# First version of the residual projection with per-sequence LoRA: split float32r matmuls, five engine programs with hand-placed semaphores, prologue and two-tile loop

A Trainium2 kernel in raw Bass, reviewed for correctness before it was run.

## The reference

~~~python
import numpy as np
import jax
import jax.numpy as jnp
def _softmax(x, axis=-1):
    return jax.nn.softmax(x, axis=axis)
def _gelu(x):
    return jax.nn.gelu(x, approximate=True)
def _silu(x):
    return jax.nn.silu(x)
def _sigmoid(x):
    return jax.nn.sigmoid(x)
def _layernorm(x, axis=-1, eps=1e-05):
    m = jnp.mean(x, axis=axis, keepdims=True)
    v = jnp.var(x, axis=axis, keepdims=True)
    return (x - m) / jnp.sqrt(v + eps)
def _scatter_add(tgt, idx, src, axis=0):
    return tgt.at[idx].add(src)
def _segment_sum(src, seg, n):
    return jax.ops.segment_sum(src, seg, n)
kernel_name = 'mk_cond_resid_d1_seqx_r4_be2393'
def setup_inputs(seed: int=0):
    np.random.seed(seed)
    _w = jnp.asarray
    def _rec_inputs():
        import jax
        import jax.numpy as jnp
        _rk = jax.random.key(seed)
        x = -0.000125 + 0.9999 * jax.random.normal(jax.random.fold_in(_rk, 1), (128, 64, 1024), jnp.float32)
        _lenS = 64 - jax.random.randint(jax.random.fold_in(_rk, 7), (128,), 0, max(1, 64 // 4) + 1, jnp.int32)
        _lenS2 = 64 - jax.random.randint(jax.random.fold_in(_rk, 8), (128,), 0, max(1, 64 // 4) + 1, jnp.int32)
        itok_B_6_15 = jax.random.randint(jax.random.fold_in(_rk, 11), (128,), 6, 16, jnp.int32)
        return (x, itok_B_6_15)
    x, itok_B_6_15 = _rec_inputs()
    def _L0_cond_setup():
        import jax, jax.numpy as jnp
        import numpy as np
        B, S, D_IN, D_OUT = (4, 512, 1024, 1024)
        RANK, MAX_LORAS = (16, 32)
        key = jax.random.key(seed)
        ks = jax.random.split(key, 6)
        x = jax.random.normal(ks[0], (B, S, D_IN), dtype=jnp.float32)
        adapter_ids = jax.random.randint(ks[1], (B,), 0, MAX_LORAS)
        base_weight = jax.random.normal(ks[2], (D_OUT, D_IN), dtype=jnp.float32) * D_IN ** (-0.5)
        base_bias = jax.random.normal(ks[3], (D_OUT,), dtype=jnp.float32) * 0.01
        lora_A_w = jax.random.normal(ks[4], (MAX_LORAS, RANK, D_IN), dtype=jnp.float32) * D_IN ** (-0.5)
        lora_B_w = jax.random.normal(ks[5], (MAX_LORAS, D_OUT, RANK), dtype=jnp.float32) * RANK ** (-0.5)
        return {'x': x, 'adapter_ids': adapter_ids, 'base_weight': base_weight, 'base_bias': base_bias, 'lora_A_w': lora_A_w, 'lora_B_w': lora_B_w}
    _L0_cond_all = _L0_cond_setup()
    _L0_cond_in = {k: v for k, v in _L0_cond_all.items() if k in ('base_weight', 'base_bias', 'lora_A_w', 'lora_B_w')}
    del _L0_cond_all
    return {'x': x, 'itok_B_6_15': itok_B_6_15, 'L0_cond_base_weight': _L0_cond_in['base_weight'], 'L0_cond_base_bias': _L0_cond_in['base_bias'], 'L0_cond_lora_A_w': _L0_cond_in['lora_A_w'], 'L0_cond_lora_B_w': _L0_cond_in['lora_B_w']}
def reference(x, itok_B_6_15, L0_cond_base_weight, L0_cond_base_bias, L0_cond_lora_A_w, L0_cond_lora_B_w):
    import jax
    import jax.numpy as jnp
    def _L0_cond_ref(x, adapter_ids, base_weight, base_bias, lora_A_w, lora_B_w):
        import jax, jax.numpy as jnp
        import numpy as np
        B, S, D_IN, D_OUT = (4, 512, 1024, 1024)
        RANK, MAX_LORAS = (16, 32)
        result = jnp.einsum('bsd,od->bso', x, base_weight) + base_bias
        A = lora_A_w[adapter_ids]
        Bw = lora_B_w[adapter_ids]
        h = jnp.einsum('bsd,brd->bsr', x, A)
        lora_out = jnp.einsum('bsr,bor->bso', h, Bw)
        result = result + lora_out
        return result.astype(x.dtype)
    x = x + _L0_cond_ref(x, itok_B_6_15, L0_cond_base_weight, L0_cond_base_bias, L0_cond_lora_A_w, L0_cond_lora_B_w)
    return x
_drawn_inputs = setup_inputs
def setup_inputs(seed=0):
    import zlib
    import numpy as np
    out = dict(_drawn_inputs(seed))
    spreads = {}
    factors = {'L0_cond_base_bias': 8.0}
    for name, (base, spread) in spreads.items():
        noise = np.random.default_rng([zlib.crc32(name.encode()), seed]).standard_normal(out[name].shape)
        drawn = base * np.exp(spread * noise) if base else spread * noise
        out[name] = jnp.asarray(drawn.astype(out[name].dtype))
    for name, factor in factors.items():
        out[name] = (out[name] * factor).astype(out[name].dtype)
    return out
~~~

## The kernel

A first version; none has passed the check yet.

The kernel computes x + x·Wᵀ + bias + LoRA for 64 tiles of 128 tokens, two sequences per tile. The residual is folded into the weight by adding an identity. Rows, weights and adapters are turned with 32×32 Vector transposes, and each operand is split into a high and a low float32r part so that three fast products give near-fp32 accuracy. A software pipeline over two slots overlaps the loads, turns, splits, base product, LoRA product and store. The prologue overlaps weight preparation with the first two tiles.

~~~python
from contextlib import ExitStack
import concourse.bass as bass
from concourse import mybir
P = 128
Q = 32
BANK = 512
ALU = mybir.AluOpType
F32 = mybir.dt.float32
F32R = mybir.dt.float32r
I32 = mybir.dt.int32
AX_X = mybir.AxisListType.X
def lora_residual(nc, x, ids, weight, bias, lora_a, lora_b, out):
    NSEQ, S, D = x.shape
    DOUT = weight.shape[0]
    NADAPT, R, _ = lora_a.shape
    NQ = P // Q
    DQ = D // NQ
    KT = DQ // Q
    SPT = P // S
    TILES = NSEQ // SPT
    XB = P // Q
    ROWS = P + SPT * R
    NW = DOUT // P
    NB = DOUT // BANK
    OPT = DOUT // Q
    assert SPT * R == Q and TILES % 2 == 0 and D == DOUT and OPT == Q
    x_rows = x.rearrange("n s d -> (n s) d")
    out_rows = out.rearrange("n s d -> (n s) d")
    with ExitStack() as ctx:
        def sb(name, shape, dt=F32):
            return ctx.enter_context(nc.sbuf_tensor(name, shape, dt))
        def psum(name, shape):
            return ctx.enter_context(nc.psum_tensor(name, shape, F32))
        def sem(name):
            return ctx.enter_context(nc.semaphore(name))
        w_raw = sb("w_raw", [P, NW, XB, DQ])
        w_turned = sb("w_turned", [P, 2, KT, P])
        w_high = sb("w_high", [P, KT, DOUT], F32R)
        w_low = sb("w_low", [P, KT, DOUT], F32R)
        rows_raw = sb("rows_raw", [P, 2, XB + 1, DQ])
        turned = sb("turned", [P, KT, ROWS])
        split = sb("split", [P, 2, 2, KT, ROWS], F32R)
        b_raw = sb("b_raw", [Q, 2, SPT, OPT * R])
        b_turned = sb("b_turned", [Q, DOUT])
        b_moving = sb("b_moving", [P, DOUT], F32R)
        b_high_copy = sb("b_high_copy", [Q, DOUT], F32R)
        h_sum = sb("h_sum", [P, Q])
        h_split = sb("h_split", [P, 3, Q], F32R)
        h_stat = sb("h_stat", [P, P], F32R)
        ident = sb("ident", [P, P])
        ident32 = sb("ident32", [P, Q])
        bias_all = sb("bias_all", [P, DOUT])
        result = sb("result", [P, 2, DOUT])
        ids_in = sb("ids_in", [1, NSEQ], I32)
        ids_f = sb("ids_f", [1, NSEQ])
        ids_neg = sb("ids_neg", [1, NSEQ])
        ids_ok = sb("ids_ok", [1, NSEQ], I32)
        acc = [[psum(f"acc{b}{n}", [P, BANK]) for n in range(NB)] for b in range(2)]
        h_acc = [psum(f"h_acc{b}", [P, BANK]) for b in range(2)]
        h_turned = psum("h_turned", [P, BANK])
        ids_landed = sem("ids_landed")
        bias_landed = sem("bias_landed")
        w_landed = [sem(f"w_landed{i}") for i in range(NW)]
        rows_landed = [sem(f"rows_landed{b}") for b in range(2)]
        b_landed = [sem(f"b_landed{b}") for b in range(2)]
        stored = [sem(f"stored{b}") for b in range(2)]
        zeroed = sem("zeroed")
        ident_ready = sem("ident_ready")
        ids_step = sem("ids_step")
        w_plus_i = sem("w_plus_i")
        w_is_turned = sem("w_is_turned")
        w_high_ready = sem("w_high_ready")
        w_ready = sem("w_ready")
        rows_turned = sem("rows_turned")
        high_ready = sem("high_ready")
        split_ready = sem("split_ready")
        base_done = sem("base_done")
        h_summed = sem("h_summed")
        h_high_ready = sem("h_high_ready")
        h_split_ready = sem("h_split_ready")
        h_is_turned = sem("h_is_turned")
        h_stat_ready = sem("h_stat_ready")
        b_is_turned = sem("b_is_turned")
        b_high_ready = sem("b_high_ready")
        b_ready = sem("b_ready")
        lora_done = sem("lora_done")
        result_ready = sem("result_ready")
        X_DMAS = NQ + NQ * SPT
        def steps(one_step):
            def run(eng):
                with eng.Fori(1, TILES // 2 - 1) as pair:
                    one_step(2 * pair, 0, pair, True)
                    one_step(2 * pair + 1, 1, pair, True)
                one_step(TILES - 2, 0, TILES // 2 - 1, False)
                one_step(TILES - 1, 1, TILES // 2 - 1, False)
            return run
        block = ctx.enter_context(nc.Block())
        @block.sync
        def _(sp):
            def adapter(t, s):
                return sp.value_load(ids_ok[0:1, bass.ds(SPT * t + s, 1)], min_val=0, max_val=NADAPT - 1)
            def load_tokens(t, b):
                for q in range(NQ):
                    sp.dma_start(
                        rows_raw[Q * q:Q * q + Q, b, 0:XB, :],
                        x_rows[bass.ds(P * t, P), DQ * q:DQ * q + DQ].rearrange("(k p) c -> p k c", p=Q),
                    ).then_inc(rows_landed[b], 16)
            def load_a(t, b):
                for s in range(SPT):
                    a = adapter(t, s)
                    for q in range(NQ):
                        sp.dma_start(
                            rows_raw[Q * q + R * s:Q * q + R * s + R, b, XB, :],
                            lora_a[bass.ds(a, 1), :, DQ * q:DQ * q + DQ].rearrange("a r c -> (a r) c"),
                        ).then_inc(rows_landed[b], 16)
            def load_b(t, b):
                for s in range(SPT):
                    a = adapter(t, s)
                    sp.dma_start(
                        b_raw[:, b, s, :],
                        lora_b[bass.ds(a, 1)].rearrange("a (p o) r -> (a p) (o r)", p=Q),
                    ).then_inc(b_landed[b], 16)
            def store(t, b):
                sp.wait_ge(result_ready, t + 1)
                sp.dma_start(out_rows[bass.ds(P * t, P), :], result[:, b, :]).then_inc(stored[b], 16)
            sp.dma_start(ids_in[:, :], ids.rearrange("(a n) -> a n", a=1)).then_inc(ids_landed, 16)
            load_tokens(0, 0)
            load_tokens(1, 1)
            sp.wait_ge(ids_step, 4)
            load_a(0, 0)
            load_a(1, 1)
            load_b(0, 0)
            load_b(1, 1)
            sp.dma_start(bias_all[:, :], bias.rearrange("(a n) -> a n", a=1).partition_broadcast(P)
                         if False else bias.rearrange("(a n) -> a n", a=1).to_broadcast([P, DOUT])
                         ).then_inc(bias_landed, 16)
            for t in range(2):
                sp.wait_ge(rows_turned, t + 1)
                load_tokens(t + 2, t)
                load_a(t + 2, t)
            store(0, 0)
            def step(t, b, pair, full):
                if full:
                    sp.wait_ge(rows_turned, t + 1)
                    load_tokens(t + 2, b)
                    load_a(t + 2, b)
                sp.wait_ge(b_is_turned, t - 1)
                load_b(t, b)
                store(t - 1, 1 - b)
            steps(step)(sp)
            store(TILES - 1, 1)
            for b in range(2):
                sp.wait_ge(stored[b], 16 * (TILES // 2))
        @block.gpsimd
        def _(pool):
            for tile in (ident, ident32):
                nc.gpsimd.memset(tile[:, :], 0.0).then_inc(zeroed, 1)
            pool.wait_ge(zeroed, 2)
            nc.gpsimd.affine_select(out=ident[:, :], in_=ident[:, :], compare_op=ALU.not_equal, fill=1.0,
                                    base=0, pattern=[[-1, P]], channel_multiplier=1).then_inc(ident_ready, 1)
            for q in range(NQ):
                nc.gpsimd.affine_select(out=ident32[:, :], in_=ident32[:, :], compare_op=ALU.not_equal,
                                        fill=1.0, base=-Q * q, pattern=[[-1, Q]],
                                        channel_multiplier=1).then_inc(ident_ready, 1)
                pool.wait_ge(ident_ready, q + 2)
        @block.scalar
        def _(act):
            def high_rows(t, b):
                act.wait_ge(rows_turned, t + 1)
                if not isinstance(t, int) or t >= 2:
                    act.wait_ge(base_done, t - 1)
                nc.scalar.copy(split[:, b, 0], turned[:, :, :]).then_inc(high_ready, 1)
            def high_b(t):
                act.wait_ge(b_is_turned, t + 1)
                if not isinstance(t, int) or t >= 1:
                    act.wait_ge(lora_done, t)
                nc.scalar.copy(b_moving[0:Q, :], b_turned[:, :])
                nc.scalar.copy(b_moving[Q:2 * Q, :], b_turned[:, :]).then_inc(b_high_ready, 1)
            def copy_h(t):
                act.wait_ge(h_is_turned, t + 1)
                nc.scalar.copy(h_stat[0:3 * Q, :], h_turned[0:3 * Q, 0:P]).then_inc(h_stat_ready, 1)
            def high_w(i):
                act.wait_ge(w_is_turned, i + 1)
                nc.scalar.copy(w_high[:, :, P * i:P * i + P], w_turned[:, i % 2]).then_inc(w_high_ready, 1)
            for i in range(NW):
                for q in range(NQ):
                    act.dma_start(
                        w_raw[Q * q:Q * q + Q, i],
                        weight[P * i:P * i + P, DQ * q:DQ * q + DQ].rearrange("(k p) c -> p k c", p=Q),
                    ).then_inc(w_landed[i], 16)
            high_w(0)
            high_rows(0, 0)
            high_w(1)
            high_rows(1, 1)
            high_w(2)
            high_w(3)
            copy_h(0)
            high_b(0)
            for i in range(4, NW):
                high_w(i)
            high_rows(2, 0)
            high_b(1)
            def step(t, b, pair, full):
                if full:
                    high_rows(t + 1, 1 - b)
                elif t == TILES - 2:
                    high_rows(t + 1, 1 - b)
                copy_h(t - 1)
                high_b(t)
            steps(step)(act)
            copy_h(TILES - 1)
        @block.tensor
        def _(pe):
            def h_products(t, b, k):
                nc.tensor.matmul(h_acc[b][:, 0:2 * Q], split[:, b, 0, k, 0:P], split[:, b, :, k, P:ROWS],
                                 start=(k == 0), stop=False, skip_group_check=True)
            def h_products_low(t, b, k):
                nc.tensor.matmul(h_acc[b][:, 0:Q], split[:, b, 1, k, 0:P], split[:, b, 0, k, P:ROWS],
                                 start=False, stop=(k == KT - 1), skip_group_check=True)
            def turn_h(t):
                pe.wait_ge(h_split_ready, t + 1)
                nc.tensor.transpose(h_turned[0:3 * Q, 0:P], h_split[:, :, :].bitcast(F32).rearrange("p a c -> p (a c)"),
                                    ident[:, :]).then_inc(h_is_turned, 1)
            def lora(t, b):
                pe.wait_ge(h_stat_ready, t + 1)
                pe.wait_ge(b_ready, t + 1)
                for n in range(NB):
                    mm = nc.tensor.matmul(acc[b][n][:, :], h_stat[0:3 * Q, :], b_moving[0:3 * Q, BANK * n:BANK * n + BANK],
                                          start=False, stop=True, skip_group_check=True)
                mm.then_inc(lora_done, 1)
            pe.wait_ge(ident_ready, 1)
            def panel(i, t):
                n, o = P * i // BANK, P * i % BANK
                for k in range(KT):
                    for lhs, w in ((0, w_high), (0, w_low), (1, w_high)):
                        mm = nc.tensor.matmul(acc[t][n][:, o:o + P], split[:, t, lhs, k, 0:P],
                                              w[:, k, P * i:P * i + P],
                                              start=(o == 0 and k == 0 and lhs == 0 and w is w_high),
                                              stop=False, skip_group_check=True)
                return mm
            for t in range(2):
                pe.wait_ge(split_ready, t + 1)
                for k in range(KT):
                    h_products(t, t, k)
                    h_products_low(t, t, k)
                mm = None
            for i in range(NW - 2):
                pe.wait_ge(w_ready, i + 1)
                panel(i, 0)
                panel(i, 1)
            pe.wait_ge(w_ready, NW)
            panel(NW - 2, 0)
            panel(NW - 1, 0).then_inc(base_done, 1)
            turn_h(0)
            panel(NW - 2, 1)
            lora(0, 0)
            panel(NW - 1, 1).then_inc(base_done, 1)
            def step(t, b, pair, full):
                pe.wait_ge(split_ready, t + 1)
                pe.wait_ge(result_ready, t - 1)
                for k in range(KT):
                    for n in range(NB):
                        nc.tensor.matmul(acc[b][n][:, :], split[:, b, 0, k, 0:P], w_high[:, k, BANK * n:BANK * n + BANK],
                                         start=(k == 0), stop=False, skip_group_check=True)
                        nc.tensor.matmul(acc[b][n][:, :], split[:, b, 0, k, 0:P], w_low[:, k, BANK * n:BANK * n + BANK],
                                         start=False, stop=False, skip_group_check=True)
                    h_products(t, b, k)
                    h_products_low(t, b, k)
                    for n in range(NB):
                        mm = nc.tensor.matmul(acc[b][n][:, :], split[:, b, 1, k, 0:P], w_high[:, k, BANK * n:BANK * n + BANK],
                                              start=False, stop=False, skip_group_check=True)
                    if k == KT - 1:
                        mm.then_inc(base_done, 1)
                    if k == 2:
                        turn_h(t - 1)
                    if k == 4:
                        lora(t - 1, 1 - b)
            steps(step)(pe)
            turn_h(TILES - 1)
            lora(TILES - 1, 1)
        @block.vector
        def _(dve):
            def turn_rows(t, b, landed):
                dve.wait_ge(rows_landed[b], 16 * X_DMAS * landed)
                if not isinstance(t, int) or t >= 1:
                    dve.wait_ge(high_ready, t)
                nc.vector.transpose(
                    turned[:, :, :].rearrange("p j (k c) -> p k j c", c=Q),
                    rows_raw[:, b].rearrange("p k (j c) -> p k j c", c=Q),
                ).then_inc(rows_turned, 1)
            def low_rows(t, b):
                dve.wait_ge(high_ready, t + 1)
                nc.vector.tensor_tensor(split[:, b, 1], turned[:, :, :], split[:, b, 0].bitcast(F32),
                                        ALU.subtract).then_inc(split_ready, 1)
            def sum_h(t, b):
                dve.wait_ge(base_done, t + 1)
                if not isinstance(t, int) or t >= 1:
                    dve.wait_ge(h_is_turned, t)
                for s in range(SPT):
                    nc.vector.tensor_reduce(
                        h_sum[S * s:S * s + S, R * s:R * s + R],
                        h_acc[b][S * s:S * s + S, 0:2 * Q].rearrange("p (a c) -> p c a", a=2)[:, R * s:R * s + R, :],
                        AX_X, ALU.add).then_inc(h_summed, 1)
                dve.wait_ge(h_summed, SPT * (t + 1))
                nc.vector.tensor_copy(h_split[:, 0, :], h_sum[:, :])
                nc.vector.tensor_copy(h_split[:, 2, :], h_sum[:, :]).then_inc(h_high_ready, 1)
                dve.wait_ge(h_high_ready, t + 1)
                nc.vector.tensor_tensor(h_split[:, 1, :], h_sum[:, :], h_split[:, 0, :].bitcast(F32),
                                        ALU.subtract).then_inc(h_split_ready, 1)
            def turn_b(t, b, landed):
                dve.wait_ge(b_landed[b], 16 * SPT * landed)
                if not isinstance(t, int) or t >= 1:
                    dve.wait_ge(b_ready, t)
                nc.vector.transpose(
                    b_turned[:, :].rearrange("p (c o) -> p o c", c=Q),
                    b_raw[:, b].rearrange("p s (o r) -> p o s r", r=R),
                ).then_inc(b_is_turned, 1)
            def low_b(t):
                dve.wait_ge(b_high_ready, t + 1)
                nc.vector.tensor_tensor(b_moving[2 * Q:3 * Q, :], b_turned[:, :], b_moving[0:Q, :].bitcast(F32),
                                        ALU.subtract).then_inc(b_ready, 1)
            def finish(t, b, landed):
                dve.wait_ge(lora_done, t + 1)
                if not isinstance(t, int) or t >= 2:
                    dve.wait_ge(stored[b], 16 * landed)
                for n in range(NB):
                    ins = nc.vector.tensor_tensor(result[:, b, BANK * n:BANK * n + BANK], acc[b][n][:, :],
                                                  bias_all[:, BANK * n:BANK * n + BANK], ALU.add)
                ins.then_inc(result_ready, 1)
            def w_panel(i):
                dve.wait_ge(w_landed[i], 16 * NQ)
                q, c = P * i // DQ, P * i % DQ
                for k in range(XB):
                    at = w_raw[Q * q:Q * q + Q, i, k, c + Q * k:c + Q * k + Q]
                    nc.vector.tensor_tensor(at, at, ident32[Q * q:Q * q + Q, :], ALU.add).then_inc(w_plus_i, 1)
                dve.wait_ge(w_plus_i, XB * (i + 1))
                if i >= 2:
                    dve.wait_ge(w_ready, i - 1)
                nc.vector.transpose(
                    w_turned[:, i % 2].rearrange("p j (k c) -> p k j c", c=Q),
                    w_raw[:, i].rearrange("p k (j c) -> p k j c", c=Q),
                ).then_inc(w_is_turned, 1)
            def w_low_panel(i):
                dve.wait_ge(w_high_ready, i + 1)
                cols = slice(P * i, P * i + P)
                nc.vector.tensor_tensor(w_low[:, :, cols], w_turned[:, i % 2], w_high[:, :, cols].bitcast(F32),
                                        ALU.subtract).then_inc(w_ready, 1)
            dve.wait_ge(ids_landed, 16)
            nc.vector.tensor_copy(ids_f[:, :], ids_in[:, :]).then_inc(ids_step, 1)
            dve.wait_ge(ids_step, 1)
            nc.vector.tensor_scalar(ids_neg[:, :], ids_f[:, :], 0.0, float(NADAPT), ALU.is_lt, ALU.mult).then_inc(ids_step, 1)
            dve.wait_ge(ids_step, 2)
            nc.vector.tensor_tensor(ids_f[:, :], ids_f[:, :], ids_neg[:, :], ALU.add).then_inc(ids_step, 1)
            dve.wait_ge(ids_step, 3)
            nc.vector.tensor_scalar(ids_ok[:, :], ids_f[:, :], 0.0, float(NADAPT - 1), ALU.max, ALU.min).then_inc(ids_step, 1)
            nc.vector.memset(h_sum[:, :], 0.0)
            dve.wait_ge(ident_ready, 1 + NQ)
            w_panel(0)
            w_low_panel(0)
            turn_rows(0, 0, 1)
            low_rows(0, 0)
            w_panel(1)
            w_low_panel(1)
            turn_rows(1, 1, 1)
            low_rows(1, 1)
            for i in range(2, NW):
                w_panel(i)
                w_low_panel(i)
            turn_b(0, 0, 1)
            low_b(0)
            sum_h(0, 0)
            turn_rows(2, 0, 2)
            low_rows(2, 0)
            finish(0, 0, 0)
            turn_b(1, 1, 1)
            low_b(1)
            def step(t, b, pair, full):
                sum_h(t - 1, 1 - b)
                if full or t == TILES - 2:
                    turn_rows(t + 1, 1 - b, pair + 1 + b)
                    low_rows(t + 1, 1 - b)
                finish(t - 1, 1 - b, pair - 1 + b)
                turn_b(t, b, pair + 1)
                low_b(t)
            steps(step)(dve)
            sum_h(TILES - 1, 1)
            finish(TILES - 1, 1, TILES // 2 - 1)
_INS = ["x", "itok_B_6_15", "L0_cond_base_weight", "L0_cond_base_bias", "L0_cond_lora_A_w", "L0_cond_lora_B_w"]
def kernel(**inputs):
    import numpy as np
    import concourse.bacc as bacc
    from concourse.bass_utils import run_bass_kernel_spmd
    nc = bacc.Bacc("TRN2", target_bir_lowering=False, num_devices=1)
    arrays, args = {}, []
    for name in _INS:
        a = np.ascontiguousarray(inputs[name])
        arrays[f"in_{name}"] = a
        args.append(nc.dram_tensor(f"in_{name}", a.shape, mybir.dt.from_np(a.dtype), kind="ExternalInput").ap())
    shape = arrays["in_x"].shape
    args.append(nc.dram_tensor("out", shape, F32, kind="ExternalOutput").ap())
    lora_residual(nc, *args)
    ran = run_bass_kernel_spmd(nc, [arrays], core_ids=[0])
    return ran.results[0]["out"]
~~~

## The check

The check is the build for the chip, then a run in the instruction-level simulator with its race detector on. The run must end, and the outputs must be finite and agree with the reference within bounds. The ways it can end:

A. it passes
B. a data race: two accesses to the same memory (SBUF, PSUM or DRAM) that nothing orders, a PSUM bank conflict among them
C. a semaphore race: a wait that different increments can meet, or an increment or clear that is not ordered with a wait and can change what the wait sees
D. deadlock or hang: instructions wait on each other for ever, whether the build finds the cycle, the simulator stops, or the run times out
E. NaN or inf turns up in an output or on the way
F. wrong values: finite, but they differ from the reference by more than the check allows
G. a read of memory that was never written or still holds another tile's data, or an access out of bounds
H. the build refuses the kernel: no space, an operand or instruction that the hardware rules do not allow, or a check of the builder such as low-precision accumulation
I. the chip stops the program with an error

## The review, before the run

With the given shapes: TILES=64, KT=8, SPT=2, NW=8, NB=2, X_DMAS=12. The loop covers t=2..61, and tiles 62 and 63 are peeled.

**Prologue order across engines (least trusted).** ScalarE runs `high_w(0)`, `high_rows(0, 0)`, `high_w(1)`, `high_rows(1, 1)`, `high_w(2)`, `high_w(3)`, `copy_h(0)`, `high_b(0)`, and only then `for i in range(4, NW): high_w(i)`.
- `copy_h(0)` waits `h_is_turned >= 1`. The only first increment is TensorE's `turn_h(0)`.
- TensorE reaches `turn_h(0)` after `pe.wait_ge(w_ready, NW)`, so it needs `w_ready = 8`.
- `w_ready` comes from `w_low_panel(i)`, which waits `w_high_ready >= i + 1`. With ScalarE stopped, `w_high_ready` stays at 4.
- VectorE therefore stops in `w_low_panel(4)`, waiting for 5, with `w_ready = 4`. TensorE finishes panels 0 to 3 and stops at `w_ready >= 5`.
- ScalarE would supply the fifth increment only after `copy_h(0)`. That closes the cycle ScalarE → TensorE → VectorE → ScalarE.
- SP has loaded tiles 0 to 3 and waits in `store(0, 0)` for `result_ready >= 1`. Nothing can free the others.

**A second cycle in the same place.** VectorE runs `turn_b(0, 0, 1)`, `low_b(0)`, `sum_h(0, 0)`. `low_b(0)` waits `b_high_ready >= 1`, which `high_b(0)` gives. `high_b(0)` stands behind `copy_h(0)`, which needs `turn_h(0)`, hence `h_split_ready`, hence `sum_h(0, 0)`. Moving the late `high_w` calls alone would not free the prologue.

**Loop order.** VectorE runs `sum_h(t-1)`, `turn_rows`, `low_rows`, `finish(t-1)`, `turn_b(t)`, `low_b(t)`. ScalarE runs `high_rows(t+1)`, `copy_h(t-1)`, `high_b(t)`. These agree, and no cycle shows.

**Bias.** `bias_landed` is incremented, but nothing waits on it. `finish` reads `bias_all` with no semaphore from that DMA. This is a race candidate, but `finish(0, 0, 0)` lies beyond the stall.

**Counts checked and safe.**
- `rows_landed`: 192 per tile per slot. `turn_rows(t + 1, 1 - b, pair + 1 + b)` matches the tiles loaded, and a slot is refilled only after `rows_turned`.
- `b_landed`: 32 per tile. The refill waits `b_is_turned >= t - 1`.
- `stored`: `pair - 1 + b` equals the earlier stores of that slot.
- `w_turned`: `w_ready >= i - 1` protects the slot.

**Buffers and banks checked and safe.**
- `turned` is protected against ScalarE's read in `high_rows(t-1)` by `high_ready >= t`, and `split` by `base_done >= t - 1`.
- `acc` is protected by `result_ready >= t - 1`. `h_acc` is protected because `low_rows(t+2)` follows `sum_h(t)` on VectorE.
- `h_turned` is protected because `lora(t-1)` has waited for `h_stat_ready` before `turn_h(t)`.
- `b_moving` is protected by `lora_done >= t` in `high_b`, which `low_b` inherits.
- PSUM uses seven of eight banks. `start` is set once per bank in the panels; the Trainium skill's page "PSUM — Partial Sum Buffer" says later columns with clear bits are overwritten, so this is right.
- SBUF comes to about 175 KiB per partition, which fits.

**Layouts and numerics.** Turned rows and weights both place d = 256q + 32j + c on partition 32q + c. The identity lands at column c + 32k + p. `b_turned` puts dout at 32p + o. The order h high, low, high meets b high, high, low. All are correct, and the three-product split should meet the tolerance. `h_sum` is zeroed off its two diagonal blocks.

**Build risks.** The B transpose has a 4-D input against a 3-D output. The moving operand `split[:, b, :, k, P:ROWS]` is [128, 2, 32] against a [128, 64] output. `tensor_reduce` takes axis and op by position. `to_broadcast` on the bias is a further unknown. Any of these could be refused, but none is plainly illegal. SBUF input pairs start in the same quadrant, and every float32r operand is written as float32r.

Before the stall, no unordered access or unwritten read was found.

A 2%, B 4%, C 1%, D 79%, E 1%, F 1%, G 1%, H 10%, I 1%.

Forecast: D.

## The result

The version deadlocked.

~~~text
DeadlockException: Deadlock detected!
simulate(): machine quiescent with 52 timeline(s) still parked — deadlock:
  core 0 I-1104: parked on DeviceAcquire { device: Engine { engine: PE, component: WAIT_STAGE }, role: OTHER, parts: DeviceParts { mask: 65535, mode: 0 } }
  core 0 I-1104: parked on SemWait { wait: SyncWait { sync_type: semaphore, id: 122, ant_name: Some("w_ready"), wait_mode: sem_ge_imm, wait_value: Some(5), wait_reg: None }, receive_overhead_ns: 29 }
  core 0 I-1105: parked on DeviceAcquire { device: Engine { engine: PE, component: WAIT_STAGE }, role: OTHER, parts: DeviceParts { mask: 65535, mode: 0 } }
  core 0 I-1106: parked on DeviceAcquire { device: Engine { engine: PE, component: WAIT_STAGE }, role: OTHER, parts: DeviceParts { mask: 65535, mode: 0 } }
  core 0 I-1107: parked on DeviceAcquire { device: Engine { engine: PE, component: WAIT_STAGE }, role: OTHER, parts: DeviceParts { mask: 65535, mode: 0 } }
  core 0 I-1108: parked on DeviceAcquire { device: Engine { engine: PE, component: WAIT_STAGE }, role: OTHER, parts: DeviceParts { mask: 65535, mode: 0 } }
  core 0 I-1109: parked on DeviceAcquire { device: Engine { engine: PE, component: WAIT_STAGE }, role: OTHER, parts: DeviceParts { mask: 65535, mode: 0 } }
  core 0 I-1110: parked on DeviceAcquire { device: Engine { engine: PE, component: WAIT_STAGE }, role: OTHER, parts: DeviceParts { mask: 65535, mode: 0 } }
  core 0 I-1111: parked on DeviceAcquire { device: Engine { engine: PE, component: WAIT_STAGE }, role: OTHER, parts: DeviceParts { mask: 65535, mode: 0 } }
  core 0 I-1121: parked on DeviceAc
~~~

## The repair

A later version passed the same check. Against the failing version:

~~~diff
--- before.py
+++ after.py
@@ -43,7 +43,6 @@
         b_raw = sb("b_raw", [Q, 2, SPT, OPT * R])
         b_turned = sb("b_turned", [Q, DOUT])
         b_moving = sb("b_moving", [P, DOUT], F32R)
-        b_high_copy = sb("b_high_copy", [Q, DOUT], F32R)
         h_sum = sb("h_sum", [P, Q])
         h_split = sb("h_split", [P, 3, Q], F32R)
         h_stat = sb("h_stat", [P, P], F32R)
@@ -75,6 +74,7 @@
         high_ready = sem("high_ready")
         split_ready = sem("split_ready")
         base_done = sem("base_done")
+        h_done = sem("h_done")
         h_summed = sem("h_summed")
         h_high_ready = sem("h_high_ready")
         h_split_ready = sem("h_split_ready")
@@ -132,20 +132,22 @@
             load_b(0, 0)
             load_b(1, 1)
             sp.dma_start(bias_all[:, :], bias.rearrange("(a n) -> a n", a=1).partition_broadcast(P)
-                         if False else bias.rearrange("(a n) -> a n", a=1).to_broadcast([P, DOUT])
                          ).then_inc(bias_landed, 16)
             for t in range(2):
                 sp.wait_ge(rows_turned, t + 1)
                 load_tokens(t + 2, t)
                 load_a(t + 2, t)
+            sp.wait_ge(b_is_turned, 1)
+            load_b(2, 0)
             store(0, 0)
             def step(t, b, pair, full):
                 if full:
                     sp.wait_ge(rows_turned, t + 1)
                     load_tokens(t + 2, b)
                     load_a(t + 2, b)
-                sp.wait_ge(b_is_turned, t - 1)
-                load_b(t, b)
+                if full or t == TILES - 2:
+                    sp.wait_ge(b_is_turned, t)
+                    load_b(t + 1, 1 - b)
                 store(t - 1, 1 - b)
             steps(step)(sp)
             store(TILES - 1, 1)
@@ -192,18 +194,15 @@
             high_rows(0, 0)
             high_w(1)
             high_rows(1, 1)
-            high_w(2)
-            high_w(3)
-            copy_h(0)
+            for i in range(2, NW):
+                high_w(i)
+                if i == 4:
+                    copy_h(0)
             high_b(0)
-            for i in range(4, NW):
-                high_w(i)
             high_rows(2, 0)
             high_b(1)
             def step(t, b, pair, full):
-                if full:
-                    high_rows(t + 1, 1 - b)
-                elif t == TILES - 2:
+                if full or t == TILES - 2:
                     high_rows(t + 1, 1 - b)
                 copy_h(t - 1)
                 high_b(t)
@@ -215,8 +214,10 @@
                 nc.tensor.matmul(h_acc[b][:, 0:2 * Q], split[:, b, 0, k, 0:P], split[:, b, :, k, P:ROWS],
                                  start=(k == 0), stop=False, skip_group_check=True)
             def h_products_low(t, b, k):
-                nc.tensor.matmul(h_acc[b][:, 0:Q], split[:, b, 1, k, 0:P], split[:, b, 0, k, P:ROWS],
-                                 start=False, stop=(k == KT - 1), skip_group_check=True)
+                mm = nc.tensor.matmul(h_acc[b][:, 0:Q], split[:, b, 1, k, 0:P], split[:, b, 0, k, P:ROWS],
+                                      start=False, stop=(k == KT - 1), skip_group_check=True)
+                if k == KT - 1:
+                    mm.then_inc(h_done, 1)
             def turn_h(t):
                 pe.wait_ge(h_split_ready, t + 1)
                 nc.tensor.transpose(h_turned[0:3 * Q, 0:P], h_split[:, :, :].bitcast(F32).rearrange("p a c -> p (a c)"),
@@ -243,15 +244,15 @@
                 for k in range(KT):
                     h_products(t, t, k)
                     h_products_low(t, t, k)
-                mm = None
             for i in range(NW - 2):
                 pe.wait_ge(w_ready, i + 1)
                 panel(i, 0)
                 panel(i, 1)
+                if i == 2:
+                    turn_h(0)
             pe.wait_ge(w_ready, NW)
             panel(NW - 2, 0)
             panel(NW - 1, 0).then_inc(base_done, 1)
-            turn_h(0)
             panel(NW - 2, 1)
             lora(0, 0)
             panel(NW - 1, 1).then_inc(base_done, 1)
@@ -293,7 +294,7 @@
                 nc.vector.tensor_tensor(split[:, b, 1], turned[:, :, :], split[:, b, 0].bitcast(F32),
                                         ALU.subtract).then_inc(split_ready, 1)
             def sum_h(t, b):
-                dve.wait_ge(base_done, t + 1)
+                dve.wait_ge(h_done, t + 1)
                 if not isinstance(t, int) or t >= 1:
                     dve.wait_ge(h_is_turned, t)
                 for s in range(SPT):
@@ -366,9 +367,10 @@
             for i in range(2, NW):
                 w_panel(i)
                 w_low_panel(i)
+                if i == 2:
+                    sum_h(0, 0)
             turn_b(0, 0, 1)
             low_b(0)
-            sum_h(0, 0)
             turn_rows(2, 0, 2)
             low_rows(2, 0)
             finish(0, 0, 0)
~~~

## Which parts matter

Each of these was run through the same check:

- only the part of the repair at lines 46 to 78 (from `b_high_copy = sb("b_high_copy", [Q, DOUT], F32R)`) of the failing version: deadlocked, as before
- only the part of the repair at lines 135 to 141 (from `if False else bias.rearrange("(a n) -> a n", a=1).to_broadcast([P, DOU`) of the failing version: deadlocked, as before
- only the part of the repair at lines 147 to 200 (from `sp.wait_ge(b_is_turned, t - 1)`) of the failing version: deadlocked, as before
- only the part of the repair at lines 246 to 251 (from `mm = None`) of the failing version: deadlocked, as before
- the repair without its part at lines 135 to 141 (from `if False else bias.rearrange("(a n) -> a n", a=1).to_broadcast([P, DOU`) of the failing version: deadlocked, as before
- the repair without its part at lines 147 to 200 (from `sp.wait_ge(b_is_turned, t - 1)`) of the failing version: deadlocked, as before

## Why

The fault is the order of the prologue on three engines. Each engine runs its own program in order, so the places in code order decide.

- **ScalarE:** `high_w(0)` to `high_w(3)` come first, then `copy_h(0)`, then `high_b(0)`. Only after these comes `for i in range(4, NW):` with `high_w(i)`.
- **VectorE:** all eight `w_panel(i)` / `w_low_panel(i)` pairs come first, then `turn_b(0, 0, 1)`, `low_b(0)` and `sum_h(0, 0)`.
- **TensorE:** the panel loop with `pe.wait_ge(w_ready, i + 1)` comes before `turn_h(0)`.

Four high panels give `w_ready` = 4. TensorE ends trip i = 3 and stops in trip i = 4 on `w_ready` 5. That is the printed wait: `ant_name: Some("w_ready")`, `wait_value: Some(5)`.

The fifth increment belongs to VectorE's `w_low_panel(4)`, which waits for `w_high_ready` 5. That increment is ScalarE's `high_w(4)`, which stands behind `copy_h(0)`. `copy_h(0)` waits for `h_is_turned` 1, which TensorE gives in `turn_h(0)`, behind the wait where it stopped. The cycle is closed. The message is cut off and as printed names no engine but PE, so the other two stops are read from the code.

At least two more cycles lie in the same lines.
- `high_b(0)` waits for `b_is_turned` 1. VectorE gives that only after all weight panels, and panel 4 needs the `high_w(4)` behind `high_b(0)`.
- `low_b(0)` stands before `sum_h(0, 0)`, but it needs `high_b(0)`. That call stands behind `copy_h(0)`, which in the end needs `sum_h(0, 0)`.

The repair removes all three by order and by the new semaphore `h_done`, so it is a cure and does not merely silence the check.
- ScalarE runs `copy_h(0)` at i == 4 inside the weight loop, and `high_b(0)` after the loop.
- TensorE runs `turn_h(0)` after panel 2.
- VectorE runs `sum_h(0, 0)` after panel 2.
- `h_done` makes that early place possible. The old `dve.wait_ge(base_done, t + 1)` would need `w_ready` 8 and close a new cycle.

The runs of parts need reading with care, since "deadlocked, as before" does not say where each one stopped.
- **Lines 147 to 200 alone:** this part holds both SP's `load_b` change and the ScalarE order. `copy_h(0)` still waits for the late `turn_h(0)`.
- **Lines 246 to 251 alone:** `turn_h(0)` then waits for a `sum_h(0, 0)` that comes too late.
- **The repair without lines 147 to 200:** by the code, `copy_h(0)` passes and `high_b(0)` holds back `high_w(4)`.
- **The repair without lines 135 to 141:** this omits the new `load_b(2, 0)` as well as the bias edit. SP's new step starts with `load_b(3, 1)`, so tile 2 is never loaded. At t = 2, `turn_b` wants `b_landed[0]` = 64 and has 32. SP waits for `b_is_turned` 3 before `load_b(4, 0)`. By the code this is a different deadlock, made by half a repair. It does not show that the bias line or the earlier `load_b` was a cause.

By reading, these have nothing to do with the fault: `b_high_copy`, `mm = None`, the merged `if full or t == TILES - 2`, and the bias expression. The move of `load_b` to one tile earlier looks like a prefetch, since the old order closes no cycle. No run separates it from the ScalarE order. The `h_done` increment and wait and the move of `sum_h` were not run alone or left out alone.

## On a chip

It would hang on a chip too: the waits form a cycle that no increment can break, whatever the timing. This rests on the code, and on the Trainium skill's page "Debugging Trainium Hangs", which names an unsatisfiable set of semaphore waits as a usual cause of a kernel hang and describes the runtime timeout that follows.

## The review in hindsight

The review was right, and its stopping point for TensorE matches the tool: "TensorE finishes panels 0 to 3 and stops at `w_ready >= 5`." The deciding step was to write out ScalarE's prologue in order and see that `copy_h(0)` stands before the loop that starts at `high_w(4)`. It then followed each wait to the engine and line that would satisfy it. It also found the cycle of `low_b(0)` and `sum_h(0, 0)`.

It left out at least one cycle. `high_b(0)` alone also blocks `high_w(4)`, because `turn_b(0, 0, 1)` comes after all weight panels on VectorE. A repair that moved only `copy_h(0)` would meet it.

The bias doubt was left open as a race candidate. The repaired version still has no wait on `bias_landed` and passed the check. The code shows an order of issue: `finish(0, 0, 0)` comes after `turn_rows(2, 0, 2)`, whose count includes loads that SP issued after the bias DMA. The Trainium skill's page "DMA: Bandwidth & Descriptors" says that completion is not first-in, first-out per issuing engine and that the order to rely on is the DMA's own completion semaphore. The pass alone is no proof for a chip, and a wait on `bias_landed` before the first `finish` would make the order explicit. The listed build risks did not come about, since the run reached the simulator.

## What to carry to other kernels

In a software pipeline with hand-placed semaphores, write each engine's prologue as a list and follow every wait to the line that increments it, then see what that line stands behind on its own engine. Look for more than one cycle: here a partial reorder of the prologue still deadlocked. When a load is moved one step earlier in a loop, check that the prologue issues the load the loop no longer makes.
